# A change to a kernel

A Trainium2 kernel in raw Bass. Each change is traced through the code before it is run; then its result is given, and at the end why.

## The inputs

The reference program's inputs, by name, type and shape:

~~~text
L0_attn_x: float32 [1, 4096, 256]
L0_attn_Wq: float32 [256, 256]
L0_attn_bq: float32 [256]
L0_attn_Wk: float32 [256, 256]
L0_attn_bk: float32 [256]
L0_attn_Wv: float32 [256, 256]
L0_attn_bv: float32 [256]
L0_attn_Wo: float32 [256, 256]
L0_attn_bo: float32 [256]
L0_attn_dp_w1: float32 [256, 128]
L0_attn_dp_b1: float32 [128]
L0_attn_ln_g: float32 [128]
L0_attn_ln_b: float32 [128]
L0_attn_dp_w2: float32 [128, 1]
L0_attn_dp_b2: float32 [1]
L0_attn_g_w1: float32 [1, 16]
L0_attn_g_b1: float32 [16]
L0_attn_g_w2: float32 [16, 1]
L0_attn_g_b2: float32 [1]
L0_ffn_w_shared_in: float32 [256, 512]
L0_ffn_w_shared_out: float32 [256, 256]
L0_ffn_w1_shared: float32 [256, 512]
L0_ffn_w2: float32 [8, 256, 256]
L0_ffn_w_gate: float32 [256, 8]
L0_ffn_gate_bias: float32 [8]
L0_c: float32 [1, 256]
L0_wmod: float32 [256, 1536]
L1_attn_Wq: float32 [256, 256]
L1_attn_Wk: float32 [256, 256]
L1_attn_Wv: float32 [256, 256]
L1_attn_Wb: float32 [256, 4]
L1_attn_Wgamma: float32 [256, 4]
L1_attn_rot_logit: float32 [4]
L1_attn_conv_q: float32 [256, 4]
L1_attn_conv_k: float32 [256, 4]
L1_attn_conv_v: float32 [256, 4]
L1_attn_o_norm_w: float32 [64]
L1_attn_Wo: float32 [256, 256]
L1_attn_frac_conv_w: float32 [4, 256, 2]
L1_attn_frac_gate_w: float32 [256, 1]
L1_attn_frac_gate_b: float32 [1]
L1_attn_mixer_norm_w: float32 [256]
L1_ffn_weight_q: int8 [256, 256]
L1_ffn_weight_scale: float32 [256]
L1_ffn_bias: float32 [256]
L1_c: float32 [1, 256]
L1_wmod: float32 [256, 1536]
~~~

## The kernel

This version passes the check below. Parts that the changes do not touch are left out, as marked.

~~~python
import concourse.bass as bass
from concourse import mybir
from contextlib import ExitStack
F32 = mybir.dt.float32
BF16 = mybir.dt.bfloat16
ACT = mybir.ActivationFunctionType
ALU = mybir.AluOpType
AX = mybir.AxisListType
P = 128
S, E = 4096, 256
T = S // P
G = S // 512
J = 4
EH = E // P
H, DH = 16, 16
HID = 128
GW = 16
LN_EPS = 1e-5
NEG = -1e30
class Steps:
    def __init__(self, *names, back=1):
        self.primed = back * len(names)
        self.at = {n: i + 1 for i, n in enumerate(names)}
        self.n = len(names)
    def __call__(self, turn, name):
        return turn * self.n + self.primed + self.at[name]
# ... lines 27 to 34 left out
def setup(nc, k, d, sb, sem, x_res, first_weights, xl, wl):
    ld = sem("loaded_weights")
    n_ld = [0]
    def load(q, dst, src):
        q.dma_start(dst, src, allow_slow_non_contiguous=True).then_inc(ld, 16)
        n_ld[0] += 16
# ... lines 41 to 51 left out
    with ExitStack() as st:
# ... lines 53 to 101 left out
        def _(dve):
# ... lines 103 to 111 left out
            def gates(l):
                two = slice(2 * l, 2 * l + 2)
# ... lines 114 to 142 left out
        def _(pe):
# ... lines 144 to 153 left out
            for l, n, at in ((0, 0, 0), (0, 1, 6), (1, 2, 0)):
                for m in range(4):
# ... lines 156 to 162 stand in the diff
    V = Steps("r1_0", "r1_1", "r1_2", "r1_3", "v", "haggr", "hrstd", "hn")
    A = Steps("hi_0", "mid_0", "hi_1", "mid_1", "hi_2", "mid_2", "hi_3", "mid_3", "hstd")
    M = Steps("qk_0", "qk_1", "qk_2", "qk_3", "vh_0", "vh_1", "vh_2", "vh_3")
    with ExitStack() as st:
        def sb(n, s, t=F32):
            return st.enter_context(nc.sbuf_tensor(f"project_{n}", s, t))
        def ps(n, s, t=F32):
            return st.enter_context(nc.psum_tensor(f"project_{n}", s, t))
        wqk, wvh, bqk, bvh = first_weights
# ... lines 172 to 182 left out
        held = sem("aggr_held")
        sheld = sem("project_sp_held")
        block = st.enter_context(nc.Block())
        qk_out = [part.rearrange("(m p) n -> p m n", p=P) for part in qk_dram]
        @block.sync
# ... lines 188 to 193 stand in the diff
                sp.sem_inc(sheld, 1)
                sp.dma_start(qk_out[0][:, :, cols], hi[:]).then_inc(hi_out, 16)
                sp.wait_ge(ad, A(g, "mid_3"))
                sp.dma_start(qk_out[1][:, :, cols], mid[:]).then_inc(mid_out, 16)
                sp.wait_ge(pd, 4 * g + 8)
                sp.dma_start(qk_out[2][:, :, cols], lo[:]).then_inc(lo_out, 16)
# ... lines 200 to 205 stand in the diff
            act.wait_ge(pd, 4)
# ... lines 207 to 215 left out
            def parts(g, more):
# ... lines 217 to 246 left out
        def _(dve):
            def normalise(g):
                xt = x_res[:, bass.ds(g * J, J), :]
# ... lines 250 to 306 left out
        def _(pe):
# ... lines 308 to 330 left out
            pe.wait_ge(wl, 16 * 8)
            pe.sem_inc(md, M.primed)
            pe.sem_inc(fmd, FM.primed)
            turn_over(0)
            with pe.Fori(0, G - 1) as g:
# ... lines 336 to 341 stand in the diff
        self.rows = sb("gate_rows", [P, 3, HID])
        self.grow = sb("gate_grow", [P, 3, GW])
        self.g2 = sb("gate_g2", [P, 2])
        self.G1 = sb("gate_G1", [P, T, GW])
        self.gate = sb("gate_gate", [P, T])
        self.wl, self.pd, self.ad = sem("gate_loaded"), sem("gate_pool"), sem("gate_act")
    def load(self, sp):
        d, wl = self.d, self.wl
        for i, n in enumerate(("ln_g", "ln_b")):
            sp.dma_start(self.rows[:, i, :], bcast(d[f"L0_attn_{n}"], P)).then_inc(wl, 16)
        sp.dma_start(self.rows[:, 2, :], bcast(d["L0_attn_dp_w2"].rearrange("a o -> (a o)"), P)).then_inc(wl, 16)
        sp.dma_start(self.grow[:, 0, :], bcast(d["L0_attn_g_w1"].rearrange("o a -> (o a)"), P)).then_inc(wl, 16)
        sp.dma_start(self.grow[:, 1, :], bcast(d["L0_attn_g_b1"], P)).then_inc(wl, 16)
        sp.dma_start(self.grow[:, 2, :], bcast(d["L0_attn_g_w2"].rearrange("a o -> (a o)"), P)).then_inc(wl, 16)
        sp.dma_start(self.g2[:, 0:1], bcast(d["L0_attn_dp_b2"], P)).then_inc(wl, 16)
        sp.dma_start(self.g2[:, 1:2], bcast(d["L0_attn_g_b2"], P)).then_inc(wl, 16)
# ... lines 358 to 364 left out
    def on_pool(self, pool):
        nc, HD, G1, pd = self.nc, self.HD, self.G1, self.pd
        row = lambda i: self.rows[:, i:i + 1, :].broadcast_to([P, T, HID])
        wide = lambda i: self.grow[:, i:i + 1, :].broadcast_to([P, T, GW])
# ... lines 369 to 378 left out
        nc.gpsimd.tensor_tensor(HD[:], HD[:], row(1), ALU.add).then_inc(pd, 1)
        pool.wait_ge(self.ad, 1)
        nc.gpsimd.tensor_tensor(HD[:], HD[:], row(2), ALU.mult).then_inc(pd, 1)
        pool.wait_ge(pd, 3)
        sum_over(HD, HID, 3)
        nc.gpsimd.tensor_scalar(HD[:, :, 0:1], HD[:, :, 0:1], self.g2[:, 0:1], None, ALU.add).then_inc(pd, 1)
        pool.wait_ge(pd, 11)
        nc.gpsimd.tensor_tensor(G1[:], HD[:, :, 0:1].broadcast_to([P, T, GW]), wide(0), ALU.mult).then_inc(pd, 1)
        pool.wait_ge(pd, 12)
        nc.gpsimd.tensor_tensor(G1[:], G1[:], wide(1), ALU.add).then_inc(pd, 1)
        pool.wait_ge(self.ad, 2)
        nc.gpsimd.tensor_tensor(G1[:], G1[:], wide(2), ALU.mult).then_inc(pd, 1)
# ... lines 391 to 393 left out
        vv = self.v17[:, :, :, 0:DH]
        nc.gpsimd.tensor_tensor(vv, vv, self.gate[:].rearrange("p (t o c) -> p t o c", o=1, c=1)
# ... lines 396 to 406 stand in the diff
    STEPS = 4 * (CH + 1)
# ... lines 408 to 413 left out
    def halves(n, half):
        ca, ka, wa = block_of(n, 2 * half)
        cb, kb, wb = block_of(n, 2 * half + 1)
        return (2 * half, ca, ka, wa, 512 - wa), (2 * half + 1, cb, kb, wb, 512)
# ... lines 418 to 434 left out
    NB = 3
    TURNS = 4
    with ExitStack() as st:
        def sb(n, s, t=F32):
# ... lines 439 to 446 stand in the diff
        maskf = sb("maskf", [P, 2, P]); maskb = sb("maskb", [P, 2, P], BF16)
        pm = [sb(f"pm{b}", [P, T, 8]) for b in range(NB)]; nm = sb("nm", [P, T])
        nmT = sb("nmT", [32, P]); rT = sb("rT", [32, P])
        parts = sb("parts", [32, 3, P], BF16)
        ES = [ps(f"ES{b}", [P, BLK]) for b in range(2)]
        MS = [ps(f"MS{b}", [P, 512]) for b in range(3)]
# ... lines 453 to 459 stand in the diff
        o_evac, first_out = sem("o_evac"), [sem(f"first_out{j}") for j in range(TILES)]
        sheld = sem("attn_sp_held")
        block = st.enter_context(nc.Block())
# ... lines 463 to 476 stand in the diff
            def turn(h, b, more):
                for j in reversed(range(TILES)):
# ... lines 479 to 481 left out
                    if isinstance(h, int) and h == H - 1 and j == TILES - 1:
                        sp.wait_ge(first_out[j], 16 * H + 16)
                        first_loads(sp)
                if more:
                    sp.wait_ge(exp_scores, HALVES * h + HALVES)
                    sp.sem_inc(sheld, 1)
                    load(h + NB, b)
# ... lines 489 to 491 left out
                    store(h, 1, j, j, last_out)
# ... lines 493 to 499 stand in the diff
            with sp.Fori(0, TURNS) as i:
                for b in range(NB):
                    turn(NB * i + b, b, True)
            for h in range(NB * TURNS, H):
                turn(h, h % NB, h + NB < H)
# ... lines 505 to 507 left out
        def _(pool):
            for b in range(NB):
                nc.gpsimd.memset(KX[b][ROWS:MAXR, :], 1.0).then_inc(ready, 1)
            def split_max(h, b, taken):
                pool.wait_ge(pv_done, STEPS * h + STEPS)
                nc.gpsimd.tensor_copy(VH[b][:].rearrange("p t (o c) -> p t o c", o=1),
                                      v17[:, :, bass.ds(h, 1), :]).then_inc(v_copied, 1)
# ... lines 515 to 539 left out
        def _(act):
# ... lines 541 to 551 left out
            with act.Fori(0, H) as h:
                for n in range(STEPS):
# ... lines 554 to 557 left out
                    for half in range(2):
                        u = 2 * n + half
                        (_, _, _, wa, _), (_, _, _, wb, _) = halves(n, half)
                        act.wait_ge(exp_scores, HALVES * h + u + 1)
                        act.wait_ge(pv_done, STEPS * h + n - 1 + 3 * STEPS)
                        nc.scalar.activation(PT[u % NPT][:, 512 - wa:512 + wb], ES[half][:, 512 - wa:512 + wb],
                                             ACT.Exp, scale=DH ** -0.5).then_inc(exp_done, 1)
            take_last(H)
        @block.vector
# ... lines 567 to 576 stand in the diff
                nc.vector.tensor_reduce(pm[r][:, i, c:c + 1], MS[slot][:, 0:w], AX.X, ALU.max).then_inc(max_taken, 1)
# ... lines 578 to 580 left out
            def take_turned(h, count, slot):
                dve.wait_ge(max_scores, count + 1)
                dve.wait_ge(split, 4 * h + 4)
                nc.vector.tensor_copy(nmT[:], MS[slot][0:T, 0:P]).then_inc(max_taken, 1)
            def stream(h, r):
                for e in range(NM):
                    count, slot = entry_count(h, e), (r + e) % 3
                    if e == TURN_AT:
                        take_turned(h - 1, count, slot)
# ... lines 590 to 602 left out
        def _(pe):
# ... lines 604 to 621 left out
            def entry(h, b, r, e):
                slot = (r + e) % 3
# ... lines 624 to 663 left out
            def turn(h, i, b, one, two):
                for n in range(STEPS):
                    todo = [(dh, e) for dh, e in entries(n) if (one, two)[dh - 1]]
                    if n == 0 and one:
                        pe.wait_ge(loaded[(b + 1) % NB], LOADS * (i + 1 + (b + 1) // NB))
                    if n == STEPS - AHEAD and two:
                        pe.wait_ge(loaded[(b + 2) % NB], LOADS * (i + 1 + (b + 2) // NB))
                    if n == STEPS - AHEAD and one and not two:
                        pe.wait_ge(max_taken, entry_count(h + 2, 0) - 2)
                        turn_max(h + 1, 0)
                    def next_entry():
                        if todo:
                            dh, e = todo.pop(0)
                            entry(h + dh, (b + dh) % NB, (b + dh - 1) % NB, e)
                    for half in range(2):
                        if n + 1 < STEPS:
                            scores(h, b, n + 1, half)
                        elif one:
                            scores(h + 1, (b + 1) % NB, 0, half)
                        next_entry()
# ... lines 684 to 696 stand in the diff
            for half in range(2):
                scores(0, 0, 0, half)
            with pe.Fori(0, TURNS) as i:
                for b in range(NB):
                    turn(NB * i + b, i, b, True, True)
            for h in range(NB * TURNS, H):
                turn(h, TURNS + (h - NB * TURNS) // NB, h % NB, h + 1 < H, h + 2 < H)
NEXP = 8
FIRST = G // 2
class FirstGroup:
    def __init__(self, sem, buffer, ot_dram):
        both = buffer[:].rearrange("p (a h n) -> p a h n", a=2, h=EH)
        self.OTg, self.LB = both[:, 0, :, :], both[:, 1, :, :]
        self.ot3 = ot_dram.rearrange("(h r) q -> h r q", r=DH + 1)
        self.ol, self.first_rec, self.divided = sem("attn_loaded"), sem("first_reciprocals"), sem("first_divided")
    def load(self, sp, q, factors):
        cols = bass.ds(q * 512, 512)
        for h in range(EH):
            hs = slice(8 * h, 8 * h + 8)
            sp.dma_start(self.OTg[:, h, :], self.ot3[hs, 0:DH, cols]).then_inc(self.ol, 16)
            sp.dma_start(self.LB[:, h, :], factors[hs, :, cols].broadcast_to([8, DH, 512])).then_inc(self.ol, 16)
    def load_first(self, sp):
# ... lines 719 to 724 left out
def layer0_weights(nc, k, d, sb, sem, x_res, w2):
# ... lines 726 to 729 left out
    wl, scaled = sem("w3_loaded"), sem("w3_scaled")
# ... lines 731 to 754 left out
def layer0_out(nc, k, d, sem, x_res, inv_dram, weights, later_loads, first_group, last_out):
# ... lines 756 to 760 left out
    A = Steps("exp", "sg_0", "sg_1", "sg_2", "sg_3")
    M = Steps("lg", "ab_0", "ab_1", "ab_2", "ab_3",
              *[n for j in range(J) for n in (f"sh_{j}", *[f"ex_{j}_{e}" for e in range(NEXP // 2)])])
    with ExitStack() as st:
        def sb(n, s, t=F32):
            return st.enter_context(nc.sbuf_tensor(f"l0out_{n}", s, t))
# ... lines 767 to 781 left out
        vd, ad, md, held = sem("p3_dve"), sem("p3_act"), sem("p3_pe"), sem("p3_held")
# ... lines 783 to 786 left out
        def _(sp):
# ... lines 788 to 795 left out
            def load(g, q):
                sp.wait_ge(fmd, FM(g - 1, "wo"))
                sp.sem_inc(sheld, 1)
                first_group.load(sp, q, inv_rows)
# ... lines 800 to 834 left out
        def _(dve):
# ... lines 836 to 841 left out
            def residual(g, q):
                xt = x_res[:, bass.ds(q * J, J), :]
# ... lines 844 to 858 left out
            def normalise(g, q):
                xt = x_res[:, bass.ds(q * J, J), :]
# ... lines 861 to 900 left out
            def experts(g, j, q):
                xt = x_res[:, bass.ds(q * J, J), :]
# ... lines 903 to 940 left out
        def _(pe):
            pe.wait_ge(scaled, 2)
            def project(g, first=False):
                if not first:
                    pe.wait_ge(fad, FA(g - 1, "hT"))
                pe.wait_ge(fvd, FV(g, "att"))
                for j in range(J):
                    dst = tp[:, j // 2, (j % 2) * E:(j % 2) * E + E]
                    for h in range(EH):
                        last = nc.tensor.matmul(dst, OTg[:, h, j * P:(j + 1) * P], wo[:, h, :],
                                                start=(h == 0), stop=(h == 1))
                last.then_inc(fmd, 1)
# ... lines 953 to 1012 left out
HB, DK = 4, 64
C = 32
CT = P // C
TAPS = 4
def layer1_weights(nc, d, sb, sem):
    wq = sb("front_wqkv", [P, EH, 3, E], F32); wl9 = sb("front_wl9", [P, EH, 9], F32); b9 = sb("front_b9", [P, 1], F32)
    cw = sb("front_cw", [P, 6, TAPS], F32); fw = sb("front_fw", [P, EH, 4, 2], F32); mw = sb("front_mw", [P, E], F32)
    mix = sb("front_mix", [P, HB], F32); trim = sb("front_trim", [P, C], F32)
    wl = sem("w4_loaded")
    def issue(sp):
        def w(dst, src):
            sp.dma_start(dst, src, allow_slow_non_contiguous=True).then_inc(wl, 16)
        for i, n in enumerate(("Wq", "Wk", "Wv")):
# ... lines 1026 to 1030 left out
        for i, n in enumerate(("conv_q", "conv_k", "conv_v")):
# ... lines 1032 to 1036 left out
        w(mix[:], bcast(d["L1_attn_rot_logit"], P))
        w(trim[:], d["c_trim"])
# ... lines 1039 to 1052 stand in the diff
            return st.enter_context(nc.sbuf_tensor(f"front_{n}", s, t))
        def ps(n, s, t=F32):
            return st.enter_context(nc.psum_tensor(f"front_{n}", s, t))
        wq, wl9, b9, cw, fw, mw, mix, trim, wl = weights
# ... lines 1057 to 1059 left out
        xn = sb("xn", [P, J, E]); hT = [sb(f"hT{b}", [P, EH, 8 + 512]) for b in range(2)]
        taps = sb("taps", [P, EH, len(SHIFTS), P])
# ... lines 1062 to 1068 stand in the diff
        fss = sb("fss", [P, J]); fsd = sb("fsd", [P, J]); frr = sb("frr", [P, J]); frg = sb("frg", [P, J])
        qkG = room[:].rearrange("p h i n -> p (h i n)").rearrange("p (j n) -> p j n", j=J)
        fx = sb("fx", [P, J, E])
        tp = ps("tp", [P, 512]); mx = ps("mx", [P, 2, 512]); pr = ps("pr", [P, 2, 512]); nat = ps("nat", [P, 512])
        gv = ps("gv", [P, 2, 512])
# ... lines 1074 to 1080 stand in the diff
        sw2, fsq, cleared, mixed, coef = sem("w4_sum"), sem("frac_squares"), sem("cleared"), sem("mixed"), sem("coefs")
        tap_set, gathered = sem("tap_diagonals"), sem("a_gathered")
        block = st.enter_context(nc.Block())
        NWL = 16 * 21
        cos_v = d["c_cos"].rearrange("(t p) f -> p t f", p=P)
        sin_v = d["c_sin"].rearrange("(t p) f -> p t f", p=P)
        @block.sync
        def _(sp):
# ... lines 1089 to 1104 stand in the diff
                sp.wait_ge(bvd, BV(g, "A"))
                for c in range(CT):
                    sp.dma_start(a_dram[g, :, c, :, :].rearrange("n i x -> i n x"),
                                 AB[C * c:C * c + C, :, :, :].rearrange("p j h x -> p (j h) x")).then_inc(xout[2], 16)
            load(0)
            def gather(g):
                n = J * HB
                sp.wait_ge(xout[2], (16 * g + 32) * CT)
                for c in range(CT):
                    sp.dma_start(AF[n * g:n * g + n, c, :, :].rearrange("n i x -> n (i x)"),
# ... lines 1115 to 1121 stand in the diff
                store(g)
            gather(G - 1)
            sp.wait_ge(gathered, 16 * CT * G)
            for s in xout:
                sp.wait_ge(s, (16 * G + 16) * (CT if s is xout[2] else 1))
        @block.gpsimd
        def _(pool):
            nc.gpsimd.memset(eps[:, 0:1], LN_EPS)
            nc.gpsimd.memset(eps[:, 1:2], 1e-6)
            nc.gpsimd.memset(hT[1][:, :, 512:], 0.0)
# ... lines 1132 to 1173 stand in the diff
            nc.scalar.activation(mix[:], mix[:], ACT.Sigmoid).then_inc(mixed, 1)
            act.wait_ge(coef, 1)
# ... lines 1176 to 1179 left out
            def modulate(g, b):
                for h in range(EH):
                    act.wait_ge(zmd, ZM(g, f"tp_{h}"))
                    if h == 0:
                        act.wait_ge(amd, AM(g - 2, "ftp"))
# ... lines 1185 to 1187 left out
            def halo(g):
                act.wait_ge(avd, AV(g - 1, f"cv_5_{TAPS - 2}"))
                nc.scalar.activation(pre[:, :, 0:3], pre[:, :, 512:515], ACT.Copy).then_inc(aad, 1)
            def take_projection(g, m):
                act.wait_ge(amd, AM(g, f"pr_{m}"))
                if m == 0:
                    act.wait_ge(aad, AA(g, "halo"))
                nc.scalar.activation(acc[:, 0, m, :], pr[:, m % 2, :], ACT.Copy, scale=cw[:, m, TAPS - 1:TAPS])
                nc.scalar.activation(pre[:, m, 3:], pr[:, m % 2, :], ACT.Copy).then_inc(aad, 1)
            def silu(g, m):
                act.wait_ge(avd, AV(g, f"cv_{m}_{TAPS - 2}"))
                act.wait_ge(bmd, BM(g - 1, "nat_3"))
                nc.scalar.activation(qkv[:, m, :], acc[:, 1, m, :], ACT.Silu).then_inc(aad, 1)
            def rates(g):
                act.wait_ge(amd, AM(g, "lg"))
                act.wait_ge(bod, BO(g - 1, "bt"))
                act.wait_ge(avd, AV(g - 1, "frg"))
                logits = pr[:, 0, 0:J * 9].rearrange("p (j e) -> p j e", e=9)
                act.sem_inc(aheld, 1)
                nc.scalar.activation(lg[:, :, 0:8], logits[:, :, 0:8], ACT.Sigmoid)
                nc.scalar.activation(lg[:, :, 8:9], logits[:, :, 8:9], ACT.Sigmoid, bias=b9[:])
# ... lines 1209 to 1215 stand in the diff
            def mixer_spread(g):
                act.wait_ge(fsq, J * g + 2 * J)
                nc.scalar.activation(fsd[:], fss[:], ACT.Sqrt, bias=eps[:, 0:1], scale=1.0 / E).then_inc(aad, 1)
# ... lines 1219 to 1222 left out
            def own_share(g):
# ... lines 1224 to 1230 stand in the diff
            def head_squares(g):
                act.wait_ge(bvd, BV(g, "ro"))
                nc.scalar.activation(te[:].rearrange("p a n i c -> p (a n i c)"),
                                     XR[:].rearrange("p a j h c -> p (a j h c)"), ACT.Square).then_inc(bad, 1)
            def head_spread(g):
                act.wait_ge(bvd, BV(g, "ss"))
                nc.scalar.activation(ssd[:], ss[:], ACT.Sqrt, bias=eps[:, 1:2]).then_inc(bad, 1)
            def take_turned(g, j):
                act.wait_ge(bmd, BM(g, f"qkT_{j}"))
                act.wait_ge(xout[3], 16 * g + 16)
                nc.scalar.activation(qkG[:, j, :], pr[:, j % 2, :], ACT.Copy).then_inc(bad, 1)
            def turn(n, b, zero, one, two):
                for m in range(4):
                    if two:
                        take_heads(n - 2, m)
                    if two and m == J - 1:
                        own_share(n - 2)
                    if one:
                        for p in ((2, 3), (), (4,), (5,))[m]:
# ... lines 1250 to 1255 stand in the diff
                    head_squares(n - 2)
# ... lines 1257 to 1259 left out
                    mixer_spread(n - 1)
# ... lines 1261 to 1276 stand in the diff
                    for m in range(2):
                        take_projection(n, m)
            act.sem_inc(zad, ZA.primed)
            act.sem_inc(aad, AA.primed)
            act.sem_inc(bad, BA.primed)
# ... lines 1282 to 1292 left out
        def _(dve):
# ... lines 1294 to 1306 left out
            def statistics(g):
                xt = x_res[:, bass.ds(g * J, J), :]
# ... lines 1309 to 1316 left out
            def normalise(g):
                xt = x_res[:, bass.ds(g * J, J), :]
# ... lines 1319 to 1325 left out
            def convolve(g, a, taps=range(TAPS - 1)):
                for t in taps:
                    for m in (a, a + 1):
                        if t == 0:
                            dve.wait_ge(aad, AA(g, f"pre_{m}"))
                        else:
                            dve.wait_ge(avd, AV(g, f"cv_{m}_{t - 1}"))
                        nc.vector.scalar_tensor_tensor(acc[:, (t + 1) % 2, m, :], pre[:, m, t:t + 512],
                                                       cw[:, m, t:t + 1], acc[:, t % 2, m, :],
                                                       ALU.mult, ALU.add).then_inc(avd, 1)
            def mixer_out(g):
                dve.wait_ge(aad, AA(g, "fstd"))
                nc.vector.reciprocal(frr[:], fsd[:]).then_inc(avd, 1)
# ... lines 1339 to 1349 stand in the diff
                    dve.wait_ge(xout[1], 16 * g + 16)
                dve.wait_ge(bmd, BM(g, f"nat_{j}"))
                nc.vector.tensor_tensor(vk[:, j, :, 0:DK], vals[:, j % 2, :].rearrange("p (h c) -> p h c", h=HB),
                                        bt4[:, j, :].rearrange("p (h o) -> p h o", o=1)
# ... lines 1354 to 1376 stand in the diff
                                        te[:].rearrange("p a n i c -> p (a n) (i c)"), AX.X, ALU.add).then_inc(bvd, 1)
            def norms(g):
                dve.wait_ge(bad, BA(g, "sstd"))
                nc.vector.reciprocal(rr[:].rearrange("p a j h o -> p (a j h o)"),
                                     ssd[:].rearrange("p a j h -> p (a j h)")).then_inc(bvd, 1)
                dve.wait_ge(bvd, BV(g, "rr"))
# ... lines 1383 to 1391 stand in the diff
            def turn(n, zero, one, two, three, following):
# ... lines 1393 to 1398 left out
                if two:
# ... lines 1400 to 1402 left out
                if two:
# ... lines 1404 to 1406 left out
                if two:
# ... lines 1408 to 1414 left out
                if two:
# ... lines 1416 to 1418 left out
                if two:
# ... lines 1420 to 1425 stand in the diff
            dve.sem_inc(zvd, ZV.primed)
            dve.sem_inc(avd, AV.primed)
            dve.sem_inc(bvd, BV.primed)
# ... lines 1429 to 1439 left out
        def _(pe):
            pe.wait_ge(wl, NWL)
# ... lines 1442 to 1450 left out
            def project(g, b, m, before=None):
                if m == 0:
                    pe.wait_ge(zad, ZA(g, "hT_1"))
                if before == "turned":
                    pe.wait_ge(bad, BA(g - 2, f"qkT_{m + 2}"))
                if before == "rates":
                    pe.wait_ge(aad, AA(g - 1, "sig"))
                if m >= 2:
                    pe.wait_ge(aad, AA(g, f"pre_{m - 2}"))
                for h in range(EH):
                    last = nc.tensor.matmul(pr[:, m % 2, :], wq[:, h, m // 2, (m % 2) * P:(m % 2) * P + P],
                                            hT[b][:, h, 8:], start=(h == 0), stop=(h == 1))
                last.then_inc(amd, 1)
            def rates(g, b):
                pe.wait_ge(aad, AA(g, "pre_4"))
                for j in range(J):
                    dst = pr[:, 0, j * 9:j * 9 + 9]
                    for h in range(EH):
                        last = nc.tensor.matmul(dst, hT[b][:, h, 8 + j * P:8 + (j + 1) * P], wl9[:, h, :],
                                                start=(h == 0), stop=(h == 1))
                last.then_inc(amd, 1)
            def mix(g, b):
# ... lines 1473 to 1556 left out
def recurrence(nc, k, d, sem, x_res, gam, AF, o_all, kn_dram, vk_dram, qk_dram, tt_dram, out):
# ... lines 1558 to 1563 left out
    V1, A1, M1 = Steps("ss", "rr", "on", "x3", back=3), Steps("sq", "ostd", "oT", back=3), Steps("otp", "wo", back=3)
# ... lines 1565 to 1567 left out
    U = 2
# ... lines 1569 to 1574 left out
    before = [sum(len(column_blocks(r)) for r in range(1, i)) for i in range(C + 1)]
    with ExitStack() as st:
        def sb(n, s, t=F32):
            return st.enter_context(nc.sbuf_tensor(f"delta_{n}", s, t))
# ... lines 1579 to 1599 left out
        turned = bank[:].rearrange("p (h n) -> p h n", h=EH)
# ... lines 1601 to 1612 left out
        wl, gm_done, gm_mm, gm_cp = sem("w5_loaded"), sem("gm_done"), sem("gm_mm"), sem("gm_copied")
# ... lines 1614 to 1616 left out
        loaded = [sem(f"tile_loaded{b}") for b in range(2)]
# ... lines 1618 to 1620 left out
        held, sheld, aheld, theld = (sem(f"p5_{n}_held") for n in ("pool", "sp", "act", "pe"))
# ... lines 1622 to 1630 left out
        def _(sp):
# ... lines 1632 to 1645 left out
            def load(t, b):
                one = bass.ds(t, 1)
                q = loaded[b]
                sp.dma_start(KN[b][:].rearrange("p h c -> p (h c)"), kn_dram[:, one, :]).then_inc(q, 16)
                sp.dma_start(VK[b][:].rearrange("p h c -> p (h c)"), vk_dram[:, one, :]).then_inc(q, 16)
                sp.dma_start(QK[b][:].rearrange("p a b c -> p (a b c)"), qk_dram[:, one, :]).then_inc(q, 16)
                for c in range(CT):
                    r = slice(C * c, C * c + C)
                    sp.dma_start(KBD[b][r, :, c, :], kn_dram[r, one, :].rearrange("p o (h c) -> p (o h) c", h=HB))\
                        .then_inc(q, 16)
# ... lines 1656 to 1742 left out
        def _(act):
# ... lines 1744 to 1772 left out
            def take_turned(n):
                act.wait_ge(m1, M1(n, "otp"))
                nc.scalar.activation(oT[:], turned, ACT.Copy, scale=onw[:]).then_inc(a1, 1)
# ... lines 1776 to 1813 left out
        def _(dve):
# ... lines 1815 to 1888 left out
            def residual(n):
                xt = x_res[:, bass.ds(n * U, U), :]
                dve.wait_ge(m1, M1(n, "wo"))
                nc.vector.tensor_tensor(xt, xt, rows, ALU.add).then_inc(v1, 1)
            def statistics(n):
                xt = x_res[:, bass.ds(n * U, U), :]
# ... lines 1895 to 1907 left out
            def normalise(n):
                xt = x_res[:, bass.ds(n * U, U), :]
# ... lines 1910 to 1931 left out
            def take_turned(n):
                dve.wait_ge(m3, M3(n, "qtp"))
                nc.vector.tensor_scalar(qT[:], turned_b, -128.0, None, ALU.max).then_inc(v3, 1)
# ... lines 1935 to 2004 left out
        def _(pe):
# ... lines 2006 to 2092 left out
            def project(n, j):
                if j == 0:
                    pe.wait_ge(a1, A1(n, "oT"))
                for h in range(EH):
                    last = nc.tensor.matmul(rows[:, j, :], oT[:, h, j * P:(j + 1) * P], wo[:, h, :],
                                            start=(h == 0), stop=(h == 1))
                if j == U - 1:
                    last.then_inc(m1, 1)
# ... lines 2101 to 2183 left out
def build(nc, d, out):
    qk_parts = nc.dram_tensor("qk_parts", [3, 2 * E, S], BF16, kind="Internal").ap()
    ot = nc.dram_tensor("attn_out", [H * (DH + 1), S], F32, kind="Internal").ap()
    inv = nc.dram_tensor("inverse_sums", [H, S], F32, kind="Internal").ap()
    kn = nc.dram_tensor("k_natural", [P, T, E], F32, kind="Internal").ap()
    vk = nc.dram_tensor("vk_beta", [P, T, 2 * E], F32, kind="Internal").ap()
# ... lines 2190 to 2192 left out
    with ExitStack() as st:
        def sb(n, s, t):
            return st.enter_context(nc.sbuf_tensor(n, s, t))
        def sem(n):
            return st.enter_context(nc.semaphore(n))
        k = {}
        x_res = sb("x_res", [P, T, E], F32)
# ... lines 2200 to 2202 left out
        xl, wl = sem("x_loaded"), sem("w1_loaded")
        first_weights = project_weights(w2)
        setup(nc, k, d, sb, sem, x_res, first_weights, xl, wl)
        with ExitStack() as first:
            def early(n, s, t):
                return first.enter_context(nc.sbuf_tensor(n, s, t))
            weights0, issue0, scale0 = layer0_weights(nc, k, d, early, sem, x_res, w2)
            after_attention = early("after_attention", [P, S // 2], F32)
            last_rows = early("last_rows", [P, 512], F32)
            last_out = sem("last_out")
            first_group = FirstGroup(sem, after_attention, ot)
            def after_max(dve):
                scale0(dve)
                first_group.divide_first(nc, dve)
            with ExitStack() as attn:
                def wide(n, s, t=F32):
                    return attn.enter_context(nc.sbuf_tensor(n, s, t))
                v17 = wide("v17", [P, T, H, DH + 1])
# ... lines 2221 to 2229 stand in the diff
        o_all = sb("o_all", [P, T, E], F32)
        recurrence(nc, k, d, sem, x_res, gam, AF, o_all, kn, vk, qk, tt, out)
def constants():
# ... lines 2233 to 2236 left out
    ang = np.arange(S, dtype=np.float32)[:, None] * inv.astype(np.float32)[None, :]
    same = i[:, None] // C == i[None, :] // C
# ... lines 2239 to 2267 left out
~~~

## The check

Each version is built for the chip and then run in the instruction-level simulator with its race detector on. The run must end, and the outputs must be finite and agree with the reference within bounds. A version can fail by a data race, a semaphore race, a deadlock, NaN or inf, wrong values, a read of memory that it has not written, or a refusal by the build. The simulator fills memory that was never written with NaN and refuses most reads of bytes that still belong to an earlier tile.

## Change 1, to the kernel above

~~~diff
--- before.py
+++ after.py
@@ -156,7 +156,7 @@
                     last = nc.tensor.matmul(colp[:, 12 * l + at + m:12 * l + at + m + 1],
                                             line[:, n, m * P:(m + 1) * P], k["ones"][0:1, 0:1], start=True, stop=True)
             last.then_inc(cols_done, 1)
-def project(nc, k, d, sem, x_res, v17, HD, qk_dram, first_weights, xl, wl):
+def project(nc, k, d, sem, x_res, v17, HD, qk_dram, first_weights, xl, wl, gate, head):
     FV = Steps("stats", "aggr", "rstd", "xn")
     FA = Steps("std", "hT")
     FM = Steps("tp")
@@ -188,6 +188,7 @@
         def _(sp):
             for out in (hi_out, mid_out, lo_out):
                 sp.sem_inc(out, 16)
+            gate.load(sp)
             with sp.Fori(0, G) as g:
                 cols = bass.ds(g * 512, 512)
                 sp.wait_ge(ad, A(g, "hi_3"))
@@ -200,6 +201,7 @@
             sp.wait_ge(hi_out, 16 * G + 16)
             sp.wait_ge(mid_out, 16 * G + 16)
             sp.wait_ge(lo_out, 16 * G + 16)
+            head.load(sp, 0, head.KX, head.QX, head.loaded)
         @block.scalar
         def _(act):
             act.wait_ge(wl, 16 * 8)
@@ -336,6 +338,18 @@
                 products(g)
                 turn_over(g + 1)
             products(G - 1)
+KPARTS = (0, 0, 0, 1, 1, 2)
+QPARTS = (0, 1, 2, 0, 1, 0)
+class FirstHead:
+    def __init__(self, sb, sem, qk_dram):
+        self.KX, self.QX = sb("head_KX", [P, S], BF16), sb("head_QX", [P, S], BF16)
+        self.loaded, self.qk_dram = sem("first_head_loaded"), qk_dram
+    def load(self, sp, h, KX, QX, landed):
+        for r in range(6):
+            sp.dma_start(KX[DH * r:DH * r + DH, :], self.qk_dram[KPARTS[r]][bass.ds(E + h * DH, DH), :])\
+                .then_inc(landed, 16)
+            sp.dma_start(QX[DH * r:DH * r + DH, :], self.qk_dram[QPARTS[r]][bass.ds(h * DH, DH), :])\
+                .then_inc(landed, 16)
 class Gate:
     def __init__(self, nc, d, sb, sem, v17, HD):
         self.nc, self.d, self.v17, self.HD = nc, d, v17, HD
@@ -396,11 +410,9 @@
                                 .broadcast_to([P, T, H, DH]), ALU.mult).then_inc(pd, 1)
         pool.wait_ge(pd, 19)
 def attention(nc, k, d, sem, v17, qk_dram, ot_dram, gate, later_loads, after_max, after_attention, last_rows, last_out,
-              first_loads):
+              first_loads, head):
     ROWS = 6 * DH
     MAXR = ROWS + 3
-    KPARTS = (0, 0, 0, 1, 1, 2)
-    QPARTS = (0, 1, 2, 0, 1, 0)
     BLK = 1024
     NPT = 4
     CH = S // 512
@@ -439,8 +451,8 @@
             return st.enter_context(nc.sbuf_tensor(f"attn_{n}", s, t))
         def ps(n, s, t=F32):
             return st.enter_context(nc.psum_tensor(f"attn_{n}", s, t))
-        KX = [sb(f"KX{b}", [P, S], BF16) for b in range(NB - 1)] + [after_attention[:].bitcast(BF16)]
-        QX = [sb(f"QX{b}", [P, S], BF16) for b in range(NB)]
+        KX = [head.KX, sb("KX1", [P, S], BF16), after_attention[:].bitcast(BF16)]
+        QX = [head.QX] + [sb(f"QX{b}", [P, S], BF16) for b in range(1, NB)]
         VH = [sb(f"VH{b}", [P, T, DH + 1]) for b in range(NB)]
         PT = [sb(f"PT{b}", [P, BLK]) for b in range(NPT)]
         OS = [sb("OS0", [P, 512]), last_rows]
@@ -453,7 +465,8 @@
         OP = ps("OP", [P, 512])
         held = sem("pool_held")
         mask_in, ready = sem("mask_in"), sem("attn_ready")
-        loaded = [sem(f"qk_loaded{b}") for b in range(NB)]
+        loaded = [head.loaded] + [sem(f"qk_loaded{b}") for b in range(1, NB)]
+        max_set = sem("max_set")
         max_scores, max_taken, negmax = sem("max_scores"), sem("max_taken"), sem("negmax")
         split, v_copied, max_rows = sem("max_split"), sem("v_copied"), sem("max_rows")
         exp_scores, exp_done, pv_done = sem("exp_scores"), sem("exp_done"), sem("pv_done")
@@ -463,14 +476,8 @@
         @block.sync
         def _(sp):
             sp.dma_start(maskf[:], d["c_mask"].rearrange("a p n -> p a n")).then_inc(mask_in, 16)
-            if gate:
-                gate.load(sp)
             def load(h, b):
-                for r in range(6):
-                    sp.dma_start(KX[b][DH * r:DH * r + DH, :],
-                                 qk_dram[KPARTS[r]][bass.ds(E + h * DH, DH), :]).then_inc(loaded[b], 16)
-                    sp.dma_start(QX[b][DH * r:DH * r + DH, :],
-                                 qk_dram[QPARTS[r]][bass.ds(h * DH, DH), :]).then_inc(loaded[b], 16)
+                head.load(sp, h, KX[b], QX[b], loaded[b])
             def store(h, s, j, c, landed):
                 sp.dma_start(ot_dram[bass.ds(h * (DH + 1), DH + 1), 512 * c:512 * c + 512],
                              OS[s][32 * j:32 * j + DH + 1, :]).then_inc(landed, 16)
@@ -493,7 +500,7 @@
             for j in range(TILES):
                 sp.sem_inc(first_out[j], 16)
             sp.sem_inc(last_out, 128)
-            for b in range(NB):
+            for b in range(1, NB):
                 load(b, b)
             if later_loads:
                 later_loads(sp)
@@ -567,10 +574,10 @@
         def _(dve):
             dve.wait_ge(mask_in, 16)
             nc.vector.tensor_copy(maskb[:], maskf[:])
-            nc.vector.memset(OP[:], 0.0)
             for b in range(NB):
                 last = nc.vector.memset(pm[b][:], NEG)
-            last.then_inc(ready, 1)
+            last.then_inc(max_set, 1)
+            nc.vector.memset(OP[:], 0.0).then_inc(ready, 1)
             def take_piece(r, count, slot, n):
                 i, c, w = pieces[n]
                 dve.wait_ge(max_scores, count + 1)
@@ -684,13 +691,14 @@
                     pv(h, b, n)
                     while todo:
                         next_entry()
-            pe.wait_ge(ready, NB + 1)
+            pe.wait_ge(max_set, 1)
             pe.sem_inc(pv_done, 3 * STEPS)
             pe.wait_ge(loaded[0], LOADS)
             for n in range(NP):
                 if n >= 3:
                     pe.wait_ge(max_taken, n - 2)
                 max_piece(0, n % 3, n)
+            pe.wait_ge(ready, NB + 1)
             pe.wait_ge(loaded[1], LOADS)
             for e in range(share[AHEAD]):
                 entry(1, 1, 0, e)
@@ -1039,14 +1047,14 @@
     return (wq, wl9, b9, cw, fw, mw, mix, trim, wl), issue
 def layer1_front(nc, k, d, sem, x_res, gam, kn_dram, vk_dram, a_dram, AF, qk_dram, weights, room, room_a):
     ZV, ZA, ZM = Steps("stats", "aggr", "rstd", "xn"), Steps("std", "hT_0", "hT_1"), Steps("tp_0", "tp_1")
-    AV = Steps(*[f"cv_{m}_{t}" for a in (0, 2, 4) for t in range(TAPS - 1) for m in (a, a + 1)], "frr", "frg", "frx")
-    BV = Steps(*[f"vb_{j}" for j in range(J)], "te_0", "te_1", "to_0", "to_1", "ra", "rb", "ro", "ss", "rr", "nrm", "A")
+    AV = Steps(*[f"cv_{m}_{t}" for a in (0, 2, 4) for t in range(TAPS - 1) for m in (a, a + 1)], "frr", "frg", "frx", "fx")
+    BV = Steps(*[f"vb_{j}" for j in range(J)], "te_0", "te_1", "to_0", "to_1", "ra", "rb", "ro", "ss", "rr", "nrm",
+               "kb", "m2", "A")
     AA = Steps("halo", *[f"pre_{m}" for m in range(6)], "sig", "fstd", *[f"silu_{m}" for m in range(6)])
     BA = Steps(*[f"X_{j}" for j in range(J)], "own", "sq", "sstd", *[f"qkT_{j}" for j in range(J)])
     AM = Steps(*[f"pr_{m}" for m in range(6)], "lg", "ftp")
     BM = Steps(*[f"nat_{j}" for j in range(J)], *[f"qkT_{j}" for j in range(J)], "G")
-    AO = Steps("fx")
-    BO = Steps("bt", "cos", "sin", "cos2", "m2", "kb")
+    BO = Steps("bt")
     SHIFTS = (0, 1, 2, 4, 8)
     with ExitStack() as st:
         def sb(n, s, t=F32):
@@ -1062,7 +1070,7 @@
         pre = sb("pre", [P, 6, 3 + 512]); acc = sb("acc", [P, 2, 6, 512]); qkv = sb("qkv", [P, 6, 512])
         lg = sb("lg", [P, J, 9]); bt4 = sb("bt4", [P, J, HB])
         X = sb("X", [P, 2, J, HB, DK]); XR = sb("XR", [P, 2, J, HB, DK]);
-        cs = sb("cs", [P, 2, J, 32]); csm = sb("csm", [P, 3, J, HB, 32])
+        cs = sb("cs", [P, 2, J, HB, 32])
         te = sb("te", [P, 2, J * HB, 2, 32]); to = sb("to", [P, 2, J * HB, 2, 32])
         ss = sb("ss", [P, 2, J, HB]); ssd = sb("ssd", [P, 2, J, HB]); rr = sb("rr", [P, 2, J, HB, 1])
         vk = sb("vk", [P, J, HB, 2 * DK]); AB = room_a[:].rearrange("p h (n c) -> p (h n) c", c=C).rearrange("p (j h) c -> p j h c", j=J)
@@ -1074,7 +1082,7 @@
         gp, vals = gv[:, :, 0:E], gv[:, :, E:]
         csl, xout = sem("cs_loaded"), [sem("kn_out"), sem("vk_out"), sem("a_out"), sem("qkT_out")]
         zvd, zad, zmd = (sem(f"front_z_{e}") for e in ("dve", "act", "pe"))
-        avd, aad, amd, aod = (sem(f"front_a_{e}") for e in ("dve", "act", "pe", "pool"))
+        avd, aad, amd = (sem(f"front_a_{e}") for e in ("dve", "act", "pe"))
         bvd, bad, bmd, bod = (sem(f"front_b_{e}") for e in ("dve", "act", "pe", "pool"))
         held, sheld, pheld = sem("p4_held"), sem("p4_sp_held"), sem("p4_pool_held")
         theld, aheld = sem("p4_pe_held"), sem("p4_act_held")
@@ -1089,16 +1097,16 @@
             for s in xout:
                 sp.sem_inc(s, 16 * CT if s is xout[2] else 16)
             def load(g):
-                tiles = bass.ds(g * J, J)
-                sp.dma_start(cs[:, 0, :, :], cos_v[:, tiles, :]).then_inc(csl, 16)
-                sp.dma_start(cs[:, 1, :, :], sin_v[:, tiles, :]).then_inc(csl, 16)
+                for i, table in enumerate((cos_v, sin_v)):
+                    for j in range(J):
+                        sp.dma_start(cs[:, i, j, :, :], table[:, bass.ds(g * J + j, 1), :].broadcast_to([P, HB, 32]))\
+                            .then_inc(csl, 16)
             def store(g):
                 tiles = bass.ds(g * J, J)
                 sp.wait_ge(bvd, BV(g, "nrm"))
                 sp.dma_start(kn_dram[:, tiles, :], XR[:, 1, :, :, :].rearrange("p j h c -> p j (h c)"))\
                     .then_inc(xout[0], 16)
-                sp.wait_ge(bod, BO(g, "kb"))
-                sp.wait_ge(bvd, BV(g, f"vb_{J - 1}"))
+                sp.wait_ge(bvd, BV(g, "kb"))
                 sp.dma_start(vk_dram[:, tiles, :], vk[:].rearrange("p j h c -> p j (h c)")).then_inc(xout[1], 16)
                 sp.wait_ge(bad, BA(g, f"qkT_{J - 1}"))
                 sp.dma_start(qk_dram[:, tiles, :], qkG[:]).then_inc(xout[3], 16)
@@ -1115,7 +1123,7 @@
                                  a_dram[g, :, c, :, :].rearrange("n i x -> n (i x)")).then_inc(gathered, 16)
             for g in range(G):
                 if g + 1 < G:
-                    sp.wait_ge(bod, BO(g, "cos2"))
+                    sp.wait_ge(bvd, BV(g, "to_1"))
                     load(g + 1)
                 if g:
                     gather(g - 1)
@@ -1132,42 +1140,14 @@
             nc.gpsimd.memset(pre[:, :, 512:], 0.0).then_inc(cleared, 1)
             pool.wait_ge(wl, NWL)
             pool.wait_ge(coef, 1)
-            def mixer(g):
-                pool.wait_ge(avd, AV(g, "frx"))
-                pool.sem_inc(pheld, 1)
-                xt = x_res[:, bass.ds(g * J, J), :]
-                nc.gpsimd.tensor_tensor(xt, xt, fx[:], ALU.add).then_inc(aod, 1)
-            def heads(g):
+            def rates(g):
                 pool.wait_ge(aad, AA(g, "sig"))
-                pool.wait_ge(bvd, BV(g - 1, "vb_3"))
-                pool.wait_ge(bod, BO(g - 1, "kb"))
+                pool.wait_ge(bvd, BV(g - 1, "m2"))
                 pool.sem_inc(pheld, 1)
                 nc.gpsimd.tensor_copy(bt4[:], lg[:, :, 0:4]).then_inc(bod, 1)
-                mb = mix[:].rearrange("p (o h c) -> p o h c", o=1, c=1).broadcast_to([P, J, HB, 32])
-                pool.wait_ge(csl, 32 * g + 32)
-                pool.wait_ge(bvd, BV(g - 1, "to_1"))
-                pool.sem_inc(pheld, 1)
-                for slot, table in enumerate((0, 1, 0)):
-                    nc.gpsimd.tensor_tensor(csm[:, slot, :, :, :], cs[:, table, :, :].rearrange("p j (o c) -> p j o c", o=1)
-                                            .broadcast_to([P, J, HB, 32]), mb, ALU.mult).then_inc(bod, 1)
-                pool.wait_ge(bvd, BV(g - 1, "A"))
-                pool.wait_ge(xout[2], 16 * CT * g + 16 * CT)
-                pool.wait_ge(bod, BO(g, "bt"))
-                pool.sem_inc(pheld, 1)
-                bt = bt4[:].rearrange("p j (h o) -> p j h o", o=1)
-                nc.gpsimd.tensor_tensor(AB[:], trim[:].rearrange("p (a b c) -> p a b c", a=1, b=1)
-                                        .broadcast_to([P, J, HB, C]), bt.broadcast_to([P, J, HB, C]),
-                                        ALU.mult).then_inc(bod, 1)
-                mixer(g)
-                pool.wait_ge(bvd, BV(g, "nrm"))
-                pool.wait_ge(xout[1], 16 * g + 16)
-                pool.sem_inc(pheld, 1)
-                nc.gpsimd.tensor_tensor(vk[:, :, :, DK:], XR[:, 1, :, :, :], bt.broadcast_to([P, J, HB, DK]),
-                                        ALU.mult).then_inc(bod, 1)
             pool.sem_inc(bod, BO.primed)
-            pool.sem_inc(aod, AO.primed)
             with pool.Fori(0, G) as g:
-                heads(g)
+                rates(g)
         @block.scalar
         def _(act):
             act.wait_ge(wl, NWL)
@@ -1209,7 +1189,7 @@
                 nc.scalar.activation(gam[:, bass.ds(g * J, J), :], logits[:, :, 4:8], ACT.Sigmoid).then_inc(aad, 1)
             def mixer_squares(g):
                 act.wait_ge(amd, AM(g, "ftp"))
-                act.wait_ge(aod, AO(g - 1, "fx"))
+                act.wait_ge(avd, AV(g - 1, "fx"))
                 for j in range(J):
                     nc.scalar.activation(fx[:, j, :], mx[:, j // 2, (j % 2) * E:(j % 2) * E + E], ACT.Square,
                                          accum_out=fss[:, j:j + 1]).then_inc(fsq, 1)
@@ -1224,7 +1204,7 @@
                 act.wait_ge(bad, BA(g, "X_3"))
                 act.wait_ge(bmd, BM(g - 1, "qkT_3"))
                 act.wait_ge(xout[0], 16 * g + 16)
-                act.wait_ge(bod, BO(g - 1, "kb"))
+                act.wait_ge(bvd, BV(g - 1, "kb"))
                 for h in range(HB):
                     last = nc.scalar.activation(XR[:, :, :, h, :], X[:, :, :, h, :], ACT.Copy, scale=omx[:, h:h + 1])
                 last.then_inc(bad, 1)
@@ -1250,6 +1230,8 @@
                             take_projection(n - 1, p)
                 if one:
                     rates(n - 1)
+                    for m in range(4):
+                        silu(n - 1, m)
                 if zero:
                     spread(n)
                 if two:
@@ -1261,16 +1243,10 @@
                 if zero:
                     modulate(n, b)
                 if two:
-                    for j in range(2):
+                    for j in range(J):
                         take_turned(n - 2, j)
                 if one:
-                    for m in range(2):
-                        silu(n - 1, m)
-                if two:
-                    for j in range(2, J):
-                        take_turned(n - 2, j)
-                if one:
-                    for m in range(2, 6):
+                    for m in range(4, 6):
                         silu(n - 1, m)
                 if zero:
                     halo(n)
@@ -1339,11 +1315,15 @@
                 dve.wait_ge(avd, AV(g, "frr"))
                 nc.vector.tensor_tensor(frg[:], frr[:], lg[:, :, 8], ALU.mult).then_inc(avd, 1)
                 dve.wait_ge(avd, AV(g, "frg"))
-                dve.wait_ge(aod, AO(g - 1, "fx"))
+                dve.sem_inc(held, 1)
                 for j in range(J):
                     last = nc.vector.scalar_tensor_tensor(fx[:, j, :], mx[:, j // 2, (j % 2) * E:(j % 2) * E + E],
                                                           frg[:, j:j + 1], mw[:], ALU.mult, ALU.mult)
                 last.then_inc(avd, 1)
+                xt = x_res[:, bass.ds(g * J, J), :]
+                dve.wait_ge(avd, AV(g, "frx"))
+                dve.sem_inc(held, 1)
+                nc.vector.tensor_tensor(xt, xt, fx[:], ALU.add).then_inc(avd, 1)
             def take_values(g, j):
                 if j == 0:
                     dve.wait_ge(bod, BO(g, "bt"))
@@ -1354,23 +1334,27 @@
                                         .broadcast_to([P, HB, DK]), ALU.mult).then_inc(bvd, 1)
             def rotate(g):
                 dve.wait_ge(bad, BA(g, "X_3"))
-                dve.wait_ge(bod, BO(g, "cos2"))
+                dve.wait_ge(csl, 128 * g + 128)
+                dve.sem_inc(held, 1)
                 Xp = X[:].rearrange("p a j h (c t) -> p a (j h) t c", t=2)
-                turns = csm[:].rearrange("p i j h c -> p (j h) i c")
-                for half, part, slots in ((0, te, slice(0, 2)), (1, to, slice(1, 3))):
+                table = cs[:].rearrange("p i j h c -> p (j h) i c")
+                for half, part in ((0, te), (1, to)):
                     for a in range(2):
                         nc.vector.tensor_tensor(part[:, a, :, :, :], Xp[:, a, :, half:half + 1, :]
-                                                .broadcast_to([P, J * HB, 2, 32]), turns[:, :, slots, :],
-                                                ALU.mult).then_inc(bvd, 1)
+                                                .broadcast_to([P, J * HB, 2, 32]), table, ALU.mult).then_inc(bvd, 1)
                 ev, od = (t[:].rearrange("p a n i c -> p (a n) i c") for t in (te, to))
                 dve.wait_ge(bvd, BV(g, "to_1"))
-                nc.vector.tensor_tensor(ev[:, :, 0, :], ev[:, :, 0, :], od[:, :, 0, :], ALU.subtract).then_inc(bvd, 1)
-                nc.vector.tensor_tensor(ev[:, :, 1, :], ev[:, :, 1, :], od[:, :, 1, :], ALU.add).then_inc(bvd, 1)
+                dve.sem_inc(held, 1)
+                nc.vector.tensor_tensor(ev[:, :, 0, :], ev[:, :, 0, :], od[:, :, 1, :], ALU.subtract).then_inc(bvd, 1)
+                nc.vector.tensor_tensor(ev[:, :, 1, :], ev[:, :, 1, :], od[:, :, 0, :], ALU.add).then_inc(bvd, 1)
                 dve.wait_ge(bvd, BV(g, "rb"))
                 dve.wait_ge(bad, BA(g, "own"))
-                nc.vector.tensor_tensor(XR[:].rearrange("p a j h c -> p (a j h c)"),
-                                        XR[:].rearrange("p a j h c -> p (a j h c)"),
-                                        te[:].rearrange("p a n i c -> p (a n i c)"), ALU.add).then_inc(bvd, 1)
+                dve.sem_inc(held, 1)
+                for h in range(HB):
+                    own = XR[:, :, :, h, :].rearrange("p a j c -> p (a j) c")
+                    turned = te[:].rearrange("p a (j h) i c -> p h (a j) (i c)", h=HB)[:, h, :, :]
+                    last = nc.vector.scalar_tensor_tensor(own, turned, mix[:, h:h + 1], own, ALU.mult, ALU.add)
+                last.then_inc(bvd, 1)
             def square_sums(g):
                 dve.wait_ge(bad, BA(g, "sq"))
                 nc.vector.tensor_reduce(ss[:].rearrange("p a j h -> p (a j h)"),
@@ -1383,9 +1367,23 @@
                 xf = XR[:].rearrange("p a j h c -> p (a j h) c")
                 nc.vector.tensor_tensor(xf, xf, rr[:].rearrange("p a j h o -> p (a j h) o")
                                         .broadcast_to([P, J * 2 * HB, DK]), ALU.mult).then_inc(bvd, 1)
+            def scaled_keys(g):
+                bt = bt4[:].rearrange("p j (h o) -> p j h o", o=1)
+                dve.wait_ge(bvd, BV(g, "nrm"))
+                dve.wait_ge(xout[1], 16 * g + 16)
+                dve.sem_inc(held, 1)
+                nc.vector.tensor_tensor(vk[:, :, :, DK:], XR[:, 1, :, :, :], bt.broadcast_to([P, J, HB, DK]),
+                                        ALU.mult).then_inc(bvd, 1)
+            def mask_factors(g):
+                bt = bt4[:].rearrange("p j (h o) -> p j h o", o=1)
+                dve.wait_ge(xout[2], 16 * CT * g + 16 * CT)
+                dve.sem_inc(held, 1)
+                nc.vector.tensor_tensor(AB[:], trim[:].rearrange("p (a b c) -> p a b c", a=1, b=1)
+                                        .broadcast_to([P, J, HB, C]), bt.broadcast_to([P, J, HB, C]),
+                                        ALU.mult).then_inc(bvd, 1)
             def mask_products(g):
                 by_bank = lambda t: t[:].rearrange("p j (a b) c -> p b (j a) c", b=2)
-                dve.wait_ge(bod, BO(g, "m2"))
+                dve.wait_ge(bvd, BV(g, "m2"))
                 dve.wait_ge(bmd, BM(g, "G"))
                 nc.vector.tensor_tensor(by_bank(AB), gp[:, :, 0:J * DK].rearrange("p b (n c) -> p b n c", c=C),
                                         by_bank(AB), ALU.mult).then_inc(bvd, 1)
@@ -1420,6 +1418,10 @@
                     norms(n - 2)
                 if one:
                     convolve(n - 1, 4, (2,))
+                if two:
+                    scaled_keys(n - 2)
+                    mask_factors(n - 2)
+                if one:
                     mixer_out(n - 1)
                 if following:
                     statistics(n + 1)
@@ -2221,9 +2223,10 @@
                 HD = wide("drift_hidden", [P, T, HID])
                 gate = Gate(nc, d, wide, sem, v17, HD)
                 parts = [qk_parts[i] for i in range(3)]
-                project(nc, k, d, sem, x_res, v17, HD, parts, first_weights, xl, wl)
+                head = FirstHead(wide, sem, parts)
+                project(nc, k, d, sem, x_res, v17, HD, parts, first_weights, xl, wl, gate, head)
                 attention(nc, k, d, sem, v17, parts, ot, gate, issue0, after_max, after_attention, last_rows, last_out,
-                          first_group.load_first)
+                          first_group.load_first, head)
             weights1, issue1 = layer1_weights(nc, d, early, sem)
             layer0_out(nc, k, d, sem, x_res, inv, weights0, issue1, first_group, last_out)
             layer1_front(nc, k, d, sem, x_res, gam, kn, vk, am, AF, qk, weights1, weights0[1], weights0[2])
~~~

### Trace

1. The diff, in order.
 - `project` gains `gate, head`. Its SP queue issues `gate.load(sp)` before the loop and `head.load(...)` for head 0 after the `hi_out`, `mid_out` and `lo_out` waits.
 - `KPARTS`, `QPARTS` and `FirstHead` move out of attention: `head_KX`, `head_QX`, `first_head_loaded`.
 - Attention takes slot 0 from `head`, loads only b=1,2 ahead of its loop, adds `max_set`, moves the `OP` memset last and splits the PE wait.
 - Front Steps: AV gains "fx", BV gains "kb","m2", AO goes, BO keeps "bt". AA is not changed.
 - Front buffers: `cs` becomes [P,2,J,HB,32], `csm` goes. `load` issues 8 DMAs; `store` and `load` wait on `bvd`.
 - Pool `heads` shrinks to `rates`. The `fx` add, scaled keys and mask factors move to DVE. `mixer_squares` and `own_share` change their waits.
 - ACT turn: `silu` 0..3 move to just after `rates(n - 1)`. `take_turned` becomes one loop and `silu` 4,5 follow it.
 - `rotate` uses unscaled tables and applies `mix` in the last add.

2. Does `head.load` read `qk_dram` before it is stored? The SP queue waits `16 * G + 16` = 144 on each of the three stores; each is primed 16 and gets 8 stores of 16. Full counts mean landed, so the reads are ordered. The row map is the same six `KPARTS`/`QPARTS` pairs. Twelve DMAs give 192 on `loaded[0]`. Ahead of its loop attention loads only b=1,2, so head 0 is not loaded into slot 0 twice.

3. Attention start. PE waits `max_set` 1, incremented on the last `pm` memset, which follows the `maskb` copy on the strict-FIFO DVE. `max_piece` writes `MS`, not `OP`. Before `entry(1, 1, 0, e)` it waits `ready` NB + 1 = 4: three Pool memsets and the `OP` memset. The ones rows of `KX[b]` and `OP` are covered there, unless `max_piece` reads those rows; its operand lines are left out. Its result would need ROWS only, so this gives no finding.

4. Space. `head_KX` and `head_QX` add 8 KiB each during `project`; project's buffer lines are left out, so no total can be formed. In front, `cs` goes from 2·4·32·4 = 1 KiB to 4 KiB, and `csm` (3·4·4·32·4 = 6 KiB) leaves: a net saving.

5. Table loads. `load(g)` gives 8·16 = 128, and DVE waits `128 * g + 128`: 128 at g=0, 512 at g=3, 1024 at g=7. `load(g + 1)` waits `BV(g, "to_1")`, the last read of `cs`, itself behind the full count. Does this wedge SP? `to_1` of g needs `store(g - 1)`, already issued on SP, and nothing issued later. Closed.

6. Rotation values. te holds xe·cos, xe·sin; to holds xo·cos, xo·sin. `ev0 - od1` = xe·cos − xo·sin and `ev1 + od0` = xe·sin + xo·cos are right. The final op is turned·mix[h] + own with both views [P,8,64]: a has stride J times that of j in each, so the merge is legal. The scale is a [P,1] fp32 operand on VectorE. Values hold.

7. BV order on DVE: vb, te, to, ra, rb, ro, ss, rr, nrm, then `scaled_keys` (kb) and `mask_factors` (m2), then A in `mask_products`, as named. kb reads `bt4` after bt; Pool rewrites `bt4` only after `BV(g - 1, "m2")`, the last reader. The store of `vk` waits kb, which is past vb_3. AB is rewritten after `xout[2]` reaches 16·CT·(g+1), so the g−1 stores have landed. Closed.

8. AV order: convolutions, frr, frg, frx, then the `x_res` add as fx. `mixer_squares(g)` rewrites `fx` after `AV(g - 1, "fx")`. DVE's own rewrite of `fx` needs the squares of the same group to be past: it relies on `AA(g, "fstd")` in `mixer_out`. That makes the AA count decisive.

9. AA is `Steps("halo", pre_0..pre_5, "sig", "fstd", silu_0..silu_5)`: halo 1, pre 2..7, sig 8, fstd 9, silu_0 10, silu_5 15; n = 15, primed 15. Which increments does ACT issue in that order? In turn n: `rates(n - 1)` gives sig, offset 8. Then the new lines `for m in range(4): silu(n - 1, m)` each do `.then_inc(aad, 1)`: offsets 9, 10, 11, 12. Only then come `spread(n)`, `head_squares(n - 2)` and `mixer_spread(n - 1)`, whose Sqrt into `fsd` increments to offset 13.

10. Who waits on offset 9? `dve.wait_ge(aad, AA(g, "fstd"))`, followed by `nc.vector.reciprocal(frr[:], fsd[:])`. For g=0 the value is 0·15 + 15 + 9 = 24. It is now reached by silu_0 of group 0; the write of `fsd` brings 28. For g=3 the wait is 69, and the Sqrt brings 73. For g=7: 129 against 133. Every turn has the same gap of four.

11. Does another edge order `fsd` before that reciprocal? DVE's printed neighbours before `mixer_out(n - 1)` are `norms(n - 2)` waiting `sstd`, `convolve(n - 1, 4, (2,))` waiting on `avd`, and `scaled_keys`/`mask_factors` waiting on `bvd`, `xout[1]`, `xout[2]`. In turn 1, `two` is off, so only the convolution stands before it, and it needs nothing of `mixer_spread(0)`. The printed DVE body waits neither on `fsq` nor on a later `aad` value. The Sqrt itself waits `fsq` behind four Square passes that also wait for PE's `ftp`. Nothing orders the read after the write.

12. The same missing edge exposes `fx`: DVE writes `fx[:, j, :]` from `mx` while ACT's Square may still write `fx` and read `mx`. `mx` is PSUM, so two engines may also meet in one bank, which the Trainium skill's PSUM page counts as a collision even for two reads.

13. Could the early silu wedge? silu_0..3 wait `cv_m_2` of n−1 and `BM(n - 2, "nat_3")`. The latter is behind `take_heads(n - 2, 3)`, already issued. The place of convolve(n−1, 2) in DVE's turn is left out; the later pieces (4) surround `norms`, so an earlier place is consistent. No deadlock follows from the printed lines. The later wait on silu_5 still has the right offset, 15.

14. Ranking. All `aad` increments come from ACT in its own order, so the wait is met by one definite but wrong increment, not by competing ones. The certain fault is the unordered pair on `fsd` (and `fx`, `mx`) between ACT and DVE, in every turn. A first-turn read of unwritten `fsd` is possible only if DVE gets there first. With the detector on, the forecast is a data race in `layer1_front`.

Verdict before the run: it fails with a data race (chance of passing: 5 in 100).

### Result

The version failed with a data race.

~~~text
RaceCondition: Single-core race (core 0)
READ(front_fsd) without proper synchronization with prior op WRITE(front_fsd) which is Activation instruction #1444, but this READ is only synchronized with Activation instructions through #1439.
Prior Instruction I-19922 : ACT Activation wait:S[frac_squares]>=8 out=[dt.float32@front_fsd_set:[[4, 128], [1, 4]]] in=[dt.float32@front_fss_set:[[4, 128], [1, 4]], dt.float32@front_eps_set:[[2, 128], [1, 1]], 0.00390625, 0] func=ActivationFunctionType.Sqrt  update:S[front_a_act]++1
Current Instruction I-20745 : DVE Reciprocal wait:S[front_a_act]>=24 out=[dt.float32@front_frr_set:[[4, 128], [1, 4]]] in=[dt.float32@front_fsd_set:[[4, 128], [1, 4]]]  update:S[front_a_dve]++1
~~~

## Trying a fix

Step 9 found it: `front_a_act` >= 24 names `fstd` of group 0, but the moved `silu_0` reaches 24, while the Sqrt writing `front_fsd` brings 28. `AA` must list `silu_0` to `silu_3` before `fstd`; moving the silus back would undo the change. This also restores step 12's edge.

~~~diff
--- before.py
+++ after.py
@@ -1051,5 +1051,6 @@
     BV = Steps(*[f"vb_{j}" for j in range(J)], "te_0", "te_1", "to_0", "to_1", "ra", "rb", "ro", "ss", "rr", "nrm",
                "kb", "m2", "A")
-    AA = Steps("halo", *[f"pre_{m}" for m in range(6)], "sig", "fstd", *[f"silu_{m}" for m in range(6)])
+    AA = Steps("halo", *[f"pre_{m}" for m in range(6)], "sig", *[f"silu_{m}" for m in range(4)], "fstd",
+               "silu_4", "silu_5")
     BA = Steps(*[f"X_{j}" for j in range(J)], "own", "sq", "sstd", *[f"qkT_{j}" for j in range(J)])
     AM = Steps(*[f"pr_{m}" for m in range(6)], "lg", "ftp")
~~~

With `fstd` at offset 13, DVE waits 28 for group 0, exactly the Sqrt's increment, and that also puts the Squares before `fx` is rewritten. The length stays 15, so priming and all other groups keep their bases, and `silu_0` to `silu_3` now match offsets 9 to 12. No space is added. The risk is a left-out wait on an early silu that also relied on `fstd`, or a deadlock or race in the moved DVE work that the first fault hid. Chance of passing: 83 in 100.

The patched version passed the check.

The pass confirms the renaming and the unchanged count of 15; the patched version was not run on a chip. The patch cures the fault: the `fstd` wait now names the Sqrt's own increment, and the Sqrt itself waits for the Squares through `frac_squares`. It gives up nothing, since the early silus stay where the change put them. "would undo the change" says too much: moving them back would undo one part of it. No other printed list needs mending.

## Why change 1 failed

The rule comes from the code: `Steps` turns a name's place in its list into a semaphore value, so a wait is sound only if ACT's increments, in their issue order, do not reach that value before the increment that the wait needs. In the passing kernel the `fstd` wait was sound, because all the silus were issued after `mixer_spread`, so the ninth increment was the Sqrt. A chip would be exposed too: the Trainium skill says engines run independently and synchronise only through semaphores, so the reciprocal could take stale or unwritten values (not run).

The trace in hindsight. The forecast was right. Steps 9 and 10 decided it; their three pairs of values recount correctly.

Step 12, that the same missing edge exposes `fx` and `mx`, is likely true, but the run does not show it: the detector stops at `fsd`, which DVE reads first. In ACT's `turn` only the three lines between `head_squares(n - 2)` and `mixer_spread(n - 1)` are left out, and the calls of `head_spread` and `mixer_squares` likely stand there, so the Squares likely follow silu_0. The gap from #1439 to #1444 fits four Squares and the Sqrt, if DVE was already synchronised with an instruction of `spread(1)` just before them; that wait is not printed.

Steps 3, 4, 11 and 13 rested partly on left-out lines. The patched version's pass settles the doubts on `max_piece`, space and deadlock for the simulator.

To carry over. When a change moves incrementing instructions on one engine, recount the `Steps` list of that engine's semaphore against the new issue order, and compare each named wait with the increment that now reaches its value.
